# A change to a kernel

A Trainium2 kernel in raw Bass for eight cores. Each change is traced through the code before it is run; then its result is given, and at the end why.

## The inputs

From the reference program:

~~~python
kernel_name = 'mk_seq_postln_d1_jaxref_1024_683f3a'
def setup_inputs(seed: int = 0):
    np.random.seed(seed)
    _w = jnp.asarray
    def _L0_attn_setup():
        import jax, jax.numpy as jnp
        import numpy as np
        DIM = 1024
        NUM_HEADS = 16
        NUM_KV_HEADS = 2
        HEAD_DIM = DIM // NUM_HEADS
        REPEATS = NUM_HEADS // NUM_KV_HEADS
        WINDOW = 256
        HALF = WINDOW // 2
        BATCH, SEQ = (2, 2048)
        key = jax.random.key(seed)
        ks = jax.random.split(key, 9)
        sc = 1.0 / np.sqrt(DIM)
        return {'x': jax.random.normal(ks[0], (BATCH, SEQ, DIM), jnp.float32), 'Wq': jax.random.normal(ks[1], (DIM, NUM_HEADS * HEAD_DIM), jnp.float32) * sc, 'bq': jax.random.normal(ks[2], (NUM_HEADS * HEAD_DIM,), jnp.float32) * 0.01, 'Wk': jax.random.normal(ks[3], (DIM, NUM_KV_HEADS * HEAD_DIM), jnp.float32) * sc, 'bk': jax.random.normal(ks[4], (NUM_KV_HEADS * HEAD_DIM,), jnp.float32) * 0.01, 'Wv': jax.random.normal(ks[5], (DIM, NUM_KV_HEADS * HEAD_DIM), jnp.float32) * sc, 'bv': jax.random.normal(ks[6], (NUM_KV_HEADS * HEAD_DIM,), jnp.float32) * 0.01, 'Wo': jax.random.normal(ks[7], (DIM, DIM), jnp.float32) * sc, 'bo': jax.random.normal(ks[8], (DIM,), jnp.float32) * 0.01}
    _L0_attn_in = _L0_attn_setup()
    def _L0_ffn_setup():
        import jax, jax.numpy as jnp
        import numpy as np
        DIM = 1024
        def _reference_tuple_inner(x, W_r, W_k, W_v, mu_r, mu_k):
            B, T, C = x.shape
            x_prev = jnp.concatenate([jnp.zeros((B, 1, C), x.dtype), x[:, :-1, :]], axis=1)
            xr = mu_r * x + (1.0 - mu_r) * x_prev
            xk = mu_k * x + (1.0 - mu_k) * x_prev
            r = jax.nn.sigmoid(jnp.einsum('btc,dc->btd', xr, W_r))
            k = jnp.einsum('btc,dc->btd', xk, W_k)
            k_act = jnp.square(jax.nn.relu(k))
            out = r * jnp.einsum('btc,dc->btd', k_act, W_v)
            new_state = x[:, -1, :]
            return (out, new_state)
        key = jax.random.key(seed)
        ks = jax.random.split(key, 6)
        B, T, C = (8, 2048, DIM)
        x = jax.random.normal(ks[0], (B, T, C), dtype=jnp.float32)
        s = 1.0 / np.sqrt(C)
        W_r = jax.random.uniform(ks[1], (C, C), jnp.float32, -s, s)
        W_k = jax.random.uniform(ks[2], (C, C), jnp.float32, -s, s)
        W_v = jax.random.uniform(ks[3], (C, C), jnp.float32, -s, s)
        mu_r = jax.random.uniform(ks[4], (C,), jnp.float32)
        mu_k = jax.random.uniform(ks[5], (C,), jnp.float32)
        return {'x': x, 'W_r': W_r, 'W_k': W_k, 'W_v': W_v, 'mu_r': mu_r, 'mu_k': mu_k}
    _L0_ffn_in = _L0_ffn_setup()
    _d = {
        "L0_attn_x": _L0_attn_in["x"],
        "L0_attn_Wq": _L0_attn_in["Wq"],
        "L0_attn_bq": _L0_attn_in["bq"],
        "L0_attn_Wk": _L0_attn_in["Wk"],
        "L0_attn_bk": _L0_attn_in["bk"],
        "L0_attn_Wv": _L0_attn_in["Wv"],
        "L0_attn_bv": _L0_attn_in["bv"],
        "L0_attn_Wo": _L0_attn_in["Wo"],
        "L0_attn_bo": _L0_attn_in["bo"],
        "L0_ffn_W_r": _L0_ffn_in["W_r"],
        "L0_ffn_W_k": _L0_ffn_in["W_k"],
        "L0_ffn_W_v": _L0_ffn_in["W_v"],
        "L0_ffn_mu_r": _L0_ffn_in["mu_r"],
        "L0_ffn_mu_k": _L0_ffn_in["mu_k"],
    }
    _x0 = _d["L0_attn_x"]
    _d["L0_attn_x"] = jax.random.normal(jax.random.fold_in(jax.random.key(seed), 1), (4, 4096, 1024), dtype=_x0.dtype)
    del _x0
    return _d
~~~

## The kernel

This version passes the check below. Parts that the changes do not touch are left out, as marked.

~~~python
import numpy as np
import concourse.bass as bass
import concourse.mybir as mybir
from concourse.bass_utils import run_bass_kernel_spmd
from contextlib import ExitStack
F32 = mybir.dt.float32
BF16 = mybir.dt.bfloat16
AF = mybir.ActivationFunctionType
ALU = mybir.AluOpType
D = 1024
KC = 8
B_ = 4
S = 4096
T = 2048
NT = 16
NR = NT + 1
# ... lines 17 to 22 stand in the diff
HSTEP = 16
NSTEP = 8 * NT + 1
HROW = 2
NH = 4
F0 = 58
BIG = 1.0e30
def pos(t, i):
    n = 8 * t + i
    return n + (n >= HSTEP)
def step(n):
    if n == HSTEP:
        return None
    return divmod(n - (n > HSTEP), 8)
def row_tile(a):
    return a if a < HROW else a - 1
def q_group(t):
    return 0 if t < 2 else 1 + (t - 2) // 4
def key_group(t):
# ... lines 41 to 50 stand in the diff
AV_AT = {}
for _n, _t, _h in AV:
    AV_AT.setdefault(_n, []).append((_t, _h))
def row_last_av(a):
    return AV_INDEX[(None, 0)] if a == HROW else AV_INDEX[(row_tile(a), 1)]
def row_first_av(a):
    return AV_INDEX[(None, 0)] if a == HROW else AV_INDEX[(row_tile(a), 0)]
def plan_units():
    units, slots = [], {}
    def put(n, u):
        slots.setdefault(n, []).append(len(units))
        units.append(u)
    fixed = {}
    for a in range(NR):
        for b in range(2):
            fixed[o_slot(a) + b] = ("o", a, b)
    early = [("q", 0, dc) for dc in range(2, 8)] + [("K", 1, 0), ("V", 0, 0), ("V", 1, 0)]
    early += [("q", 1, dc) for dc in range(8)]
    for g in range(2, 5):
        early += [("K", g, 0), ("V", g, 0)] + [("q", g, dc) for dc in range(8)]
# ... lines 71 to 75 left out
    put(-1, ("K", 0, 0))
# ... lines 77 to 79 left out
    while early or ffn:
        if n in fixed:
            put(n, fixed[n])
        elif n < F0:
# ... lines 84 to 89 left out
            put(n, ffn.pop(0))
        n += 1
    assert not early
    return units, slots, n
UNITS, SLOT, NUNIT = plan_units()
# ... lines 95 to 101 stand in the diff
    DVE_COUNT.append((DVE_COUNT[-1] if DVE_COUNT else 0) + (_u[0] not in BY_ACT))
def slot_of(u):
    return UNIT_SLOT[INDEX[u]]
def mix_slot(h):
    return (52, 83, 115, 143)[h]
def mix_plan():
    at = {}
    for h in range(NH):
        ops = [("d", h, 0), ("d", h, 1)] + [("xk", h, c) for c in range(8)] + [("xr", h, c) for c in range(8)]
        rate = 2
        for k, op in enumerate(ops):
            at.setdefault(mix_slot(h) + k // rate, []).append(op)
        at.setdefault(mix_slot(h) + 18 // rate, []).append(("prev", h, 0))
    return at
MIX = mix_plan()
def y_slot(a):
    n = o_slot(a) + 5
    t = row_tile(a)
    if a > HROW and t % 4 == 0 and t:
        n = max(n, mix_slot(t // 4 - 1) + 10)
    if a > HROW and t % 4 == 1 and t > 4:
        n = max(n, mix_slot(t // 4 - 1) + 11)
    return n
def build_nc():
    nc = bass.Bass("TRN2", target_bir_lowering=False)
    st = ExitStack()
    def dram(name, shape, kind="ExternalInput"):
        return nc.dram_tensor(name, shape, F32, kind=kind)
    def sb(name, shape, dt=BF16):
        return st.enter_context(nc.sbuf_tensor(name, shape, dt))
    def sem(name):
        return st.enter_context(nc.semaphore(name))
    xt_in = [dram("xt%d" % g, [4, 128, 2 * XW[g]]) for g in range(5)]
    xres = dram("xres", [NR * 128, D])
    wq_in = dram("wq", [8, 128, D])
    wk_in = dram("wk", [128, D])
    wv_in = dram("wv", [128, D])
    wo_in = dram("wo", [KC, 128, D])
    wr_in = dram("wr", [KC, 128, D])
    wkf_in = dram("wkf", [KC, 128, D])
# ... lines 142 to 149 stand in the diff
    early = sb("early", [128, 4104])
    w16o = sb("w16o", [128, KC, D])
    w16r = sb("w16r", [128, KC, D])
    w16kf = sb("w16kf", [128, KC, D])
# ... lines 154 to 160 stand in the diff
    qh = sb("qh", [128, 64])
    ph = sb("ph", [128, 384])
    pth = sb("pth", [128, 3, 128])
    ao = sb("ao", [128, 2, 8, 128])
    zx = sb("zx", [128, 2, D], F32)
    yT = sb("yT", [128, KC, 528])
    krelu = sb("krelu", [128, 2, 512])
    zb = sb("zb", [128, 2, D], F32)
# ... lines 169 to 177 stand in the diff
    shal = sb("shal", [128, 2], F32)
    st1 = sb("st1", [128, 2, 12], F32)
# ... lines 180 to 186 stand in the diff
    w16k = early[:, 0:1024].rearrange("p (a b) -> p a b", b=128)
    w16v = early[:, 1024:2048].rearrange("p (a b) -> p a b", b=128)
    q0 = early[:, 2048:2048 + 8 * 257].rearrange("p (a b) -> p a b", b=257)
    dif = early[:, 0:4096].rearrange("p (a b) -> p a b", b=512)
    xk = bufx[:, 1, :].rearrange("p (a b) -> p a b", b=512)
# ... lines 192 to 198 stand in the diff
    d_wk, d_wv, d_wo = sem("d_wk"), sem("d_wv"), sem("d_wo")
    d_wr, d_wkf, d_wvf = sem("d_wr"), sem("d_wkf"), sem("d_wvf")
    d_wq = [sem("d_wq%d" % j) for j in range(8)]
    d_x0 = [sem("d_x0%d" % j) for j in range(4)]
    d_xt = [None] + [sem("d_xt%d" % g) for g in range(1, 5)]
# ... lines 204 to 224 stand in the diff
                e.wait_ge(s_ex, n - 1)
            if n == HSTEP:
                e.wait_ge(s_qh, 1)
                for g in range(2):
                    mm = e.matmul(psc[64 * g:64 * g + 64, 2 * (n % 2), 0:KB], qh[64 * g:64 * g + 64, :],
                                  k16[64 * g:64 * g + 64, 0:KB], start=True, stop=False,
                                  tile_position=(64 * g, 64 * g), skip_group_check=True)
                for g in range(2):
                    mm = masked(n, 0, g, g, 1)
                mm.then_inc(s_qk, 1)
                return
            t, i = step(n)
            if i == 0:
                e.wait_ge(s_ea, ACT_COUNT[INDEX[("K", key_group(t), 0)]])
            if t in (0, 2, 6, 10, 14):
                e.wait_ge(s_ea, ACT_COUNT[INDEX[("q", q_group(t), i)]])
            for x in range(2):
                for g in range(2):
                    s = g ^ x
                    lo = 128 * t + 64 * x
                    if t < 2:
                        q = q0[64 * g:64 * g + 64, i, 1 + lo:65 + lo]
                    else:
                        q = qy[64 * g:64 * g + 64, t, i, 64 * x:64 * x + 64]
                    mm = e.matmul(psc[64 * s:64 * s + 64, 2 * (n % 2) + x, 0:KB], q,
                                  k16[64 * g:64 * g + 64, 64 + lo:64 + lo + KB],
                                  start=True, stop=False, tile_position=(64 * g, 64 * s),
                                  skip_group_check=True)
            for x in range(2):
                for g in range(2):
                    mm = masked(n, x, g, g ^ x, 0)
            mm.then_inc(s_qk, 1)
        def unit(u):
            kind, a, b = UNITS[u]
            bank = u % 2
            if u >= 2:
                if UNITS[u - 2][0] in BY_ACT:
# ... lines 262 to 278 stand in the diff
                for kc in range(KC):
                    mm = e.matmul(pm[:, bank, 0:QHI[a] - QLO[a]],
                                  bufq[:, b, 128 * kc:128 * kc + 128],
                                  xt(a, kc, QLO[a], QHI[a]),
                                  start=(kc == 0), stop=(kc == KC - 1))
            elif kind == "o":
# ... lines 285 to 288 left out
                for kc in range(KC):
                    mm = e.matmul(pm[:, bank, :], ao[:, a % 2, kc, :], w16o[:, kc, 512 * b:512 * b + 512],
                                  start=(kc == 0), stop=(kc == KC - 1))
            elif kind == "k":
                if a == 0 and b == 0:
                    e.wait_ge(d_wkf, 128)
                for kc in range(KC):
                    if b == 0:
                        e.wait_ge(s_mix, 16 * a + kc + 1)
                    mm = e.matmul(pm[:, bank, :], w16kf[:, kc, 128 * b:128 * b + 128], xk[:, kc, :],
                                  start=(kc == 0), stop=(kc == KC - 1))
            elif kind == "r":
# ... lines 301 to 305 left out
                for kc in range(KC):
                    mm = e.matmul(pm[:, bank, :], xr[:, kc, 128 * t:128 * t + 128],
                                  w16r[:, kc, 512 * b:512 * b + 512],
                                  start=(kc == 0), stop=(kc == KC - 1))
            else:
                h, t = divmod(a, 4)
                if t == 0 and b == 0:
                    e.wait_ge(s_ka, 8 * h + 8)
                if a == 0 and b == 0:
                    e.wait_ge(d_wvf, 128)
                for kc in range(KC):
                    mm = e.matmul(pm[:, bank, :], kact[:, kc, 128 * t:128 * t + 128],
# ... lines 318 to 344 stand in the diff
                                  tile_position=(64 * x, 64 * g), skip_group_check=True)
# ... lines 346 to 352 stand in the diff
                             pth[:, 1 + k, 64 * g:64 * g + 64:8],
                             start=(k == 0), stop=False,
                             tile_position=(0, 64 * g), skip_group_check=True)
            for g in range(2):
                mm = e.matmul(po[64 * g:64 * g + 64, 0, 0:8], v16[64:128, 0, 64 * g:64 * g + 64],
                              pth[64:128, 0, 64 * g:64 * g + 64:8],
                              start=False, stop=True,
                              tile_position=(64, 64 * g), skip_group_check=True)
            mm.then_inc(s_av, 1)
        for u in SLOT[-1]:
            unit(u)
        e.wait_ge(d_mask, 16)
        e.wait_ge(d_ident, 16)
        scores(0)
        for n in range(NSLOT):
            if n + 1 < NSTEP:
# ... lines 369 to 374 stand in the diff
                else:
                    values(t, half)
    def scalar(e):
        e.add_instruction(mybir.InstLoadActFuncSet(
            name=nc.get_next_instruction_name(), act_func_set_id=0, ins=[], outs=[]))
        def exps(n):
            if n == HSTEP:
                e.wait_ge(s_mx, n + 1)
                e.activation(ph[:, 64:384], psc[:, 2 * (n % 2), 0:KB], AF.Exp,
                             bias=nmax[:, n % 4, 0:1],
# ... lines 385 to 392 stand in the diff
                                 bias=nmax[:, n % 4, x:x + 1],
                                 accum_out=sall[:, t % 2, 2 * i + x:2 * i + x + 1])
            a.then_inc(s_ex, 1)
        def evac(u):
            kind, a, b = UNITS[u]
            if kind not in BY_ACT:
# ... lines 399 to 422 stand in the diff
                        e.wait_ge(d_cols, 16)
                    e.activation(q0[:, b, :], src[:, 0:257], AF.Identity,
                                 bias=bq_s[:, b:b + 1]).then_inc(s_ea, 1)
                else:
                    w = QHI[a]
                    t0 = 2 + 4 * (a - 1)
                    e.activation(qy[:, t0:t0 + w // 128, b, :],
                                 src[:, 0:w].rearrange("p (t c) -> p t c", c=128),
                                 AF.Identity, bias=bq_s[:, b:b + 1]).then_inc(s_ea, 1)
            elif kind == "k":
                e.activation(krelu[:, b % 2, :], src, AF.Relu).then_inc(s_ea, 1)
            else:
                if a == 0 and b == 0:
                    e.wait_ge(s_mm, INDEX[("q", 4, 7)] + 1)
                if a >= 2 and b == 0:
                    e.wait_ge(s_ed, DVE_COUNT[INDEX[("v", a - 2, 1)]])
                e.activation(th[a % 2][:, 512 * b:512 * b + 512], src, AF.Tanh,
                             scale=0.5).then_inc(s_ea, 1)
        def square(h, dc):
            e.wait_ge(s_ea, ACT_COUNT[INDEX[("k", h, dc)]])
            if h >= 1 and dc == 0:
                e.wait_ge(s_mm, INDEX[("v", 4 * h - 1, 1)] + 1)
            if h == 0 and dc == 0:
                e.wait_ge(s_mm, INDEX[("q", 4, 7)] + 1)
            e.activation(kact[:, dc, :], krelu[:, dc % 2, :], AF.Square).then_inc(s_ka, 1)
        def ao_out(t, half):
            k = AV_INDEX[(t, half)]
            e.wait_ge(s_av, k + 1)
# ... lines 451 to 469 stand in the diff
            for t, half in AV_AT.get(n - 1, ()):
                ao_out(t, half)
            if n < NSTEP:
                exps(n)
            for u in SLOT.get(n - 1, ()):
                if UNITS[u][0] == "k":
                    square(UNITS[u][1], UNITS[u][2])
            for a in range(NR):
                if n == o_slot(a) + 2:
                    e.wait_ge(s_ed, DVE_COUNT[INDEX[("o", a, 1)]])
                    e.activation(y_place(a), zx[:, a % 2, :], AF.Square,
                                 accum_out=st1[:, a % 2, 2:3]).then_inc(s_sq1, 1)
                if n == o_slot(a) + 4:
                    e.wait_ge(s_ln1, a + 1)
                    e.activation(y_place(a), zx[:, a % 2, :], AF.Identity, scale=st1[:, a % 2, 8:9],
                                 bias=st1[:, a % 2, 9:10]).then_inc(s_y, 1)
            for r in range(NT):
                if n == slot_of(("v", r, 1)) + 1:
                    e.wait_ge(s_z2, r + 1)
                    e.activation(junk[:, :], zb[:, r % 2, :], AF.Square,
                                 accum_out=st2[:, r % 2, 2:3]).then_inc(s_sq2, 1)
                if n == slot_of(("v", r, 1)) + 3:
                    e.wait_ge(s_ln2, r + 1)
                    e.activation(zb[:, r % 2, :], zb[:, r % 2, :], AF.Identity,
                                 scale=st2[:, r % 2, 8:9],
                                 bias=st2[:, r % 2, 9:10]).then_inc(s_o, 1)
            for u in SLOT.get(n, ()):
# ... lines 497 to 509 stand in the diff
            e.tensor_reduce(nmax[:, n % 4, 0:b], psc[:, 2 * (n % 2):2 * (n % 2) + b, 0:KB],
                            mybir.AxisListType.X, ALU.max, negate=True).then_inc(s_mx, 1)
        def recip(t, j):
            e.wait_ge(s_ex, pos(t, 2 * j + 1) + 1)
            e.reciprocal(rall[:, t % 2, 4 * j:4 * j + 4], sall[:, t % 2, 4 * j:4 * j + 4]).then_inc(s_rc, 1)
        def norm(t, j, i):
            if i % 2 == 0:
                e.wait_ge(s_rc, 4 * t + j + 1)
            for x in range(2):
                p = p16[:, i, KB * x:KB * x + KB]
                op = e.tensor_scalar(p, p, rall[:, t % 2, 2 * i + x:2 * i + x + 1], None, ALU.mult)
            if i % 2 == 1:
                op.then_inc(s_nm, 1)
        def norm_halo():
            e.wait_ge(s_ex, HSTEP + 1)
            e.reciprocal(shal[:, 1:2], shal[:, 0:1]).then_inc(s_rch, 1)
            e.wait_ge(s_rch, 1)
            e.tensor_scalar(ph[:, 64:384], ph[:, 64:384], shal[:, 1:2], None, ALU.mult).then_inc(s_nmh, 1)
        def evac(u):
            kind, a, b = UNITS[u]
            if kind in BY_ACT:
# ... lines 531 to 540 stand in the diff
                e.wait_ge(s_ea, ACT_COUNT[INDEX[("r", a, b)]])
                if a >= 2 and b == 0:
                    e.wait_ge(d_out[a % 2], 16 * (a // 2))
                e.scalar_tensor_tensor(zb[:, a % 2, 512 * b:512 * b + 512],
                                       th[a % 2][:, 512 * b:512 * b + 512], 1.0, src,
                                       ALU.add, ALU.mult).then_inc(s_ed, 1)
                if b == 1:
                    e.wait_ge(s_ed, DVE_COUNT[u])
                    e.scalar_tensor_tensor(zb[:, a % 2, :], zb[:, a % 2, :], 0.5,
                                           qy[:, a, :, :].rearrange("p a b -> p (a b)"),
                                           ALU.mult, ALU.add,
                                           accum_out=st2[:, a % 2, 0:1]).then_inc(s_z2, 1)
        def mix(op, h, c):
            if op == "d":
                if c == 0:
                    for t in range(4):
                        e.wait_ge(d_yT[t], 16 * (h + 1))
                    if h == 0:
                        e.wait_ge(d_yh, 16)
                        e.wait_ge(s_mm, INDEX[("V", 4, 0)] + 1)
                        e.wait_ge(s_qk, pos(2, 0))
                e.tensor_tensor(dif[:, 4 * c:4 * c + 4, :], yT[:, 4 * c:4 * c + 4, 16:528],
                                yT[:, 4 * c:4 * c + 4, 15:527], ALU.subtract).then_inc(s_d, 1)
            elif op == "prev":
                e.wait_ge(s_mix, 16 * h + 16)
                e.tensor_copy(yT[:, :, 15:16], yT[:, :, 527:528]).then_inc(s_pc, 1)
            else:
                if op == "xk" and c in (0, 4):
                    e.wait_ge(s_d, 2 * h + 1 + c // 4)
                if c == 0:
                    last = [("q", 3, 7), ("k", h - 1, 7)] if op == "xk" else [("q", 4, 7), ("r", 4 * h - 1, 1)]
                    e.wait_ge(s_mm, INDEX[last[h >= 1]] + 1)
# ... lines 573 to 582 stand in the diff
                        recip(t, j)
                        norm(t, j, 2 * j)
                    if n == pos(t, 2 * j + 1) + 2:
                        norm(t, j, 2 * j + 1)
            if n == HSTEP - 4:
                e.wait_ge(s_ea, ACT_COUNT[INDEX[("q", 0, 7)]])
                e.tensor_copy(qh[:, :].rearrange("p (i r) -> p i r", r=8),
                              q0[:, :, 0:1].broadcast_to([128, 8, 8])).then_inc(s_qh, 1)
            if n == HSTEP + 1:
                norm_halo()
            for op in MIX.get(n, ()):
                mix(*op)
            for u in SLOT.get(n, ()):
                evac(u)
    def gpsimd(e):
        def x_piece(g, j):
            w = 2 * XW[g]
            e.dma_start(bufx[:, g % 2, w * j:w * j + w], xt_in[g].ap()[j]) \
                .then_inc(d_x0[j] if g == 0 else d_xt[g], 16)
        def wq_piece(j):
            e.dma_start(bufq[:, j, :], wq_in.ap()[j]).then_inc(d_wq[j], 16)
        e.dma_start(early[:, 0:1024], wk_in.ap()).then_inc(d_wk, 16)
# ... lines 605 to 607 left out
        e.dma_start(mask[:, :, :, :], mask_in.ap()).then_inc(d_mask, 16)
        e.dma_start(ident[:, :], ident_in.ap()).then_inc(d_ident, 16)
        for j in range(1, 4):
            wq_piece(j)
        e.dma_start(early[:, 1024:2048], wv_in.ap()).then_inc(d_wv, 16)
# ... lines 613 to 616 left out
        e.dma_start(bo_s[:, :], bo_in.ap()).then_inc(d_bo, 16)
        n_p = 0
        def small(ins):
            nonlocal n_p
            n_p += 1
            ins.then_inc(s_p, 1)
            e.wait_ge(s_p, n_p)
        def mean(stat, two):
            total = stat[:, 0:1]
            if two:
                small(e.tensor_tensor(stat[:, 3:4], stat[:, 0:1], stat[:, 1:2], ALU.add))
                total = stat[:, 3:4]
            small(e.tensor_scalar(stat[:, 4:5], total, -1.0 / D, 0.0, ALU.mult, ALU.add))
            small(e.tensor_tensor(stat[:, 5:6], stat[:, 4:5], stat[:, 4:5], ALU.mult))
        def rstd(stat, masked, done):
            small(e.tensor_scalar(stat[:, 6:7], stat[:, 2:3], 1.0 / D, 1e-5, ALU.mult, ALU.add))
            small(e.tensor_tensor(stat[:, 7:8], stat[:, 6:7], stat[:, 5:6], ALU.subtract))
            if masked:
                small(e.tensor_tensor(stat[:, 10:11], stat[:, 7:8], mhalf[:, :], ALU.pow))
                small(e.tensor_tensor(stat[:, 8:9], stat[:, 10:11], m_lo, ALU.mult))
# ... lines 637 to 652 stand in the diff
                if n == 8:
                    e.wait_ge(s_mm, INDEX[("V", 0, 0)] + 1)
# ... lines 655 to 662 stand in the diff
                x_piece(3, n - 19)
            if 23 <= n < 31:
                e.dma_start(w16kf[:, n - 23, :], wkf_in.ap()[n - 23]).then_inc(d_wkf, 16)
            if 34 <= n < 38:
                if n == 34:
                    e.wait_ge(s_mm, INDEX[("q", 2, 7)] + 1)
# ... lines 669 to 671 left out
            if 47 <= n < 55:
                e.dma_start(w16vf[:, n - 47, :], wvf_in.ap()[n - 47]).then_inc(d_wvf, 16)
            for a in range(NR):
                if n == o_slot(a) + 2:
                    e.wait_ge(s_ed, DVE_COUNT[INDEX[("o", a, 1)]])
# ... lines 677 to 684 stand in the diff
                    mean(st2[:, r % 2, :], False)
                    e.wait_ge(s_sq2, r + 1)
# ... lines 687 to 698 stand in the diff
                e.wait_ge(s_av, AV_INDEX[(t - 1, j // 2)] + 1)
            e.dma_start(pt[:, 2 * j:2 * j + 2, :, :].rearrange("p a c q -> p (a c) q"),
                        p16[:, 2 * j:2 * j + 2, :].rearrange("p a b -> p (a b)"),
                        transpose=True).then_inc(d_pt[j], 16)
# ... lines 703 to 710 stand in the diff
                e.wait_ge(s_pc, h)
# ... lines 712 to 728 stand in the diff
            for r in range(NT):
                if n == slot_of(("v", r, 1)) + 4:
                    e.wait_ge(s_o, r + 1)
                    e.dma_start(out.ap()[128 * r:128 * r + 128, :], zb[:, r % 2, :]) \
                        .then_inc(d_out[r % 2], 16)
        e.wait_ge(d_out[0], 16 * NT // 2)
        e.wait_ge(d_out[1], 16 * NT // 2)
    with nc.Block() as block:
        @block.sync
        def _(e):
            sync(e)
        @block.gpsimd
        def _(e):
            gpsimd(e)
        @block.tensor
        def _(e):
            tensor(e)
        @block.scalar
        def _(e):
            scalar(e)
        @block.vector
        def _(e):
            vector(e)
    st.close()
# ... lines 753 to 755 left out
def _get_nc():
    global _NC_CACHE
    if _NC_CACHE is None:
        _NC_CACHE = build_nc()
    return _NC_CACHE
def _by_chunks(w):
    return np.ascontiguousarray(w.reshape(KC, 128, w.shape[1]))
def _rows_first(w):
    n = w.shape[1]
    return np.ascontiguousarray(w.reshape(KC, 128, n).transpose(1, 0, 2))
def _host_inputs(L0_attn_x, L0_attn_Wq, L0_attn_bq, L0_attn_Wk, L0_attn_bk,
                 L0_attn_Wv, L0_attn_bv, L0_attn_Wo, L0_attn_bo,
                 L0_ffn_W_r, L0_ffn_W_k, L0_ffn_W_v, L0_ffn_mu_r, L0_ffn_mu_k):
    x = np.ascontiguousarray(np.asarray(L0_attn_x, dtype=np.float32))
    heads = np.array([h for i in range(8) for h in (i, 8 + i)])
    order = (heads[:, None] * 64 + np.arange(64)[None, :]).reshape(-1)
    wq = _rows_first(np.asarray(L0_attn_Wq, np.float32)[:, order])
    w = np.arange(KB)[None, :]
    masks = []
    for r in (np.arange(128)[:, None] % 64, np.full((128, 1), 63)):
        m = np.where((w >= r) & (w <= r + 255), 0.0, -BIG).reshape(128, 5, 64)
        masks.append(m[:, 0:5:4, :])
    shared = dict(
        wq=np.ascontiguousarray(wq.reshape(128, KC, 8, 128).transpose(2, 0, 1, 3)).reshape(8, 128, D),
        wk=_rows_first(np.asarray(L0_attn_Wk, np.float32)).reshape(128, D),
        wv=_rows_first(np.asarray(L0_attn_Wv, np.float32)).reshape(128, D),
        wo=_by_chunks(np.asarray(L0_attn_Wo, np.float32)[order, :]),
        wr=_by_chunks(np.asarray(L0_ffn_W_r, np.float32).T),
# ... lines 784 to 791 stand in the diff
    for core in range(8):
        b, h = divmod(core, 2)
        t0 = h * T
        lo = t0 - 192
        xp = np.zeros((XC, D), dtype=np.float32)
        s_lo, s_hi = max(lo, 0), min(lo + XC, S)
        xp[s_lo - lo:s_hi - lo, :] = x[b, s_lo:s_hi, :]
        xT = np.ascontiguousarray(xp.T).reshape(KC, 128, XC).transpose(1, 0, 2)
# ... lines 800 to 806 stand in the diff
        cols[:, 20:28] = np.asarray(L0_ffn_mu_k, np.float32).reshape(8, 128).T
        m = dict(shared)
        for g in range(5):
            xg = xT[:, :, XO[g]:XO[g] + XW[g]].reshape(128, 4, 2 * XW[g])
            m["xt%d" % g] = np.ascontiguousarray(xg.transpose(1, 0, 2))
        rows = [xp[192 + 128 * t:320 + 128 * t, :] for t in range(NT)]
        rows.insert(HROW, np.broadcast_to(xp[191:192, :], (128, D)))
        m["xres"] = np.ascontiguousarray(np.concatenate(rows, 0))
        m["cols"] = cols
        in_maps.append(m)
    return in_maps
def kernel(**inputs):
# ... lines 819 to 821 left out
    full = np.empty((B_, S, D), dtype=np.float32)
    for core in range(8):
        b, h = divmod(core, 2)
        full[b, h * T:(h + 1) * T, :] = np.asarray(res.results[core]["out"])
    return full
~~~

## The check

Each version is built for the chip and then run in the instruction-level simulator with its race detector on. The run must end, and the outputs must be finite and agree with the reference within bounds. A version can fail by a data race, a semaphore race, a deadlock, NaN or inf, wrong values, a read of memory that it has not written, or a refusal by the build. The simulator fills memory that was never written with NaN and refuses most reads of bytes that still belong to an earlier tile. The race detector takes semaphore waits and drains, with what follows from them, as order. Queue order serves between TensorE's matmuls and transposes, except in the row-tile case below; on another engine it does not order a compute instruction's write after an earlier compute instruction's read, whatever the distance. It also counts as data races, when nothing orders them, two engines on one PSUM bank and 32-partition quadrant, reads included; two matmuls from different row tiles of one tiling mode into one bank and quadrant; and two Pool instructions in which different Q7 cores both read or both write the same 16 partitions, the cores being counted from each operand's start partition. A wait on an engine's compute instruction covers its earlier compute instructions. Most reads of SBUF or PSUM bytes last written under another tensor's name are refused, padding included.

## Change 1, to the kernel above

~~~diff
--- before.py
+++ after.py
@@ -17,6 +17,8 @@
 XC = 2368
 XO = (0, 448, 960, 1472, 1984)
 XW = (448, 512, 512, 512, 384)
+VT = (4, 4, 4, 4, 3)
+TP = 6
 QLO = (191, 0, 0, 0, 0)
 QHI = (448, 512, 512, 512, 256)
 KB = 320
@@ -41,10 +43,18 @@
     return (t + 3) // 4
 def o_slot(a):
     if a <= HROW:
-        return (20, 23, 27)[a]
+        return (20, 23, 28)[a]
     return pos(row_tile(a), 7) + 8
+def zx_slot(a):
+    return 13 + 2 * a if a < 2 else o_slot(a - 2) + 5
 def av_slot(t, half):
     return pos(t, 4 * half + 3) + 5
+TPS = sorted([(pos(t, i) + 3, t, i) for t in range(TP) for i in range(8)]
+             + [(HSTEP + 2, None, 0)], key=lambda x: x[0])
+TP_INDEX = {(t, i): k for k, (_, t, i) in enumerate(TPS)}
+TP_AT = {}
+for _n, _t, _i in TPS:
+    TP_AT.setdefault(_n, []).append((_t, _i))
 AV = sorted([(av_slot(t, h), t, h) for t in range(NT) for h in range(2)] + [(HSTEP + 6, None, 0)],
             key=lambda x: x[0])
 AV_INDEX = {(t, h): k for k, (_, t, h) in enumerate(AV)}
@@ -95,7 +105,7 @@
 INDEX = {u: k for k, u in enumerate(UNITS)}
 UNIT_SLOT = {k: n for n, us in SLOT.items() for k in us}
 NSLOT = NUNIT + 8
-BY_ACT = "KVqkr"
+BY_ACT = "Kqkr"
 ACT_COUNT, DVE_COUNT = [], []
 for _u in UNITS:
     ACT_COUNT.append((ACT_COUNT[-1] if ACT_COUNT else 0) + (_u[0] in BY_ACT))
@@ -142,8 +152,9 @@
     wvf_in = dram("wvf", [KC, 128, D])
     cols_in = dram("cols", [128, 32])
     bo_in = dram("bo", [128, D])
+    bv_in = dram("bv", [128, 128])
     mask_in = dram("mask", [128, 2, 2, 64])
-    ident_in = dram("ident", [128, 64])
+    ident_in = dram("ident", [128, 128])
     out = dram("out", [T, D], "ExternalOutput")
     bufx = sb("bufx", [128, 2, 4096])
     bufq = sb("bufq", [128, 8, D])
@@ -154,7 +165,6 @@
     w16vf = sb("w16vf", [128, KC, D])
     qy = sb("qy", [128, NT, 8, 128])
     k16 = sb("k16", [128, XC])
-    vt = sb("vt", [128, 512])
     v16 = sb("v16", [128, 19, 128])
     p16 = sb("p16", [128, 8, 2 * KB])
     pt = sb("pt", [128, 8, 5, 128])
@@ -169,9 +179,10 @@
     junk = sb("junk", [128, D])
     bo_s = sb("bo_s", [128, D], F32)
     mask = sb("mask_s", [128, 2, 2, 64])
-    ident = sb("ident_s", [128, 64])
+    ident = sb("ident_s", [128, 128])
     cols = sb("cols_s", [128, 32], F32)
-    bkm = sb("bkm", [128, 4], F32)
+    bv_b = sb("bv_b", [128, 128], F32)
+    bkm = sb("bkm", [128, 2], F32)
     nmax = sb("nmax", [128, 4, 2], F32)
     sall = sb("sall", [128, 2, 16], F32)
     rall = sb("rall", [128, 2, 16], F32)
@@ -180,7 +191,8 @@
     st2 = sb("st2", [128, 2, 12], F32)
     mhalf = sb("mhalf", [128, 1], F32)
     psc = st.enter_context(nc.psum_tensor("psc", [128, 4, 512], F32))
-    po = st.enter_context(nc.psum_tensor("po", [128, 2, 512], F32))
+    po = st.enter_context(nc.psum_tensor("po", [128, 2, 256], F32))
+    ptp = st.enter_context(nc.psum_tensor("ptp", [128, 1024], BF16))
     pm = st.enter_context(nc.psum_tensor("pm", [128, 2, 512], F32))
     def xt(g, kc, lo, hi):
         return bufx[:, g % 2, kc * XW[g] + lo:kc * XW[g] + hi]
@@ -192,7 +204,7 @@
     xr = bufx[:, 0, :].rearrange("p (a b) -> p a b", b=512)
     kact = bufq[:, 0:4, :].rearrange("p a (b c) -> p (a b) c", c=512)
     th = [bufq[:, 4 + 2 * h:6 + 2 * h, :].bitcast(F32).rearrange("p a b -> p (a b)") for h in range(2)]
-    bq_s, bk_s, bv_s = cols[:, 0:8], cols[:, 8:9], cols[:, 9:10]
+    bq_s, bk_s = cols[:, 0:8], cols[:, 8:9]
     m_lo, m_hi = cols[:, 10:11], cols[:, 11:12]
     mur_s, muk_s = cols[:, 12:20], cols[:, 20:28]
     d_cols, d_mask, d_ident, d_bo = sem("d_cols"), sem("d_mask"), sem("d_ident"), sem("d_bo")
@@ -204,21 +216,22 @@
     d_xres = [sem("d_xres%d" % j) for j in range(2)]
     d_out = [sem("d_out%d" % j) for j in range(2)]
     d_pt = [sem("d_pt%d" % j) for j in range(4)]
-    d_pth, d_vt = sem("d_pth"), sem("d_vt")
+    d_bv = sem("d_bv")
     d_yT = [sem("d_yT%d" % j) for j in range(4)]
     d_yh = sem("d_yh")
-    s_qk, s_mm, s_av = sem("s_qk"), sem("s_mm"), sem("s_av")
+    s_qk, s_mm, s_av, s_tp = sem("s_qk"), sem("s_mm"), sem("s_av"), sem("s_tp")
     s_cst, s_mx, s_rc, s_nm = sem("s_cst"), sem("s_mx"), sem("s_rc"), sem("s_nm")
     s_rch, s_nmh, s_qh = sem("s_rch"), sem("s_nmh"), sem("s_qh")
+    s_te = sem("s_te")
     s_ed, s_z2, s_pc, s_d, s_mix = sem("s_ed"), sem("s_z2"), sem("s_pc"), sem("s_d"), sem("s_mix")
     s_ex, s_ea, s_ao, s_sq1 = sem("s_ex"), sem("s_ea"), sem("s_ao"), sem("s_sq1")
     s_y, s_ka, s_sq2, s_o = sem("s_y"), sem("s_ka"), sem("s_sq2"), sem("s_o")
-    s_p, s_ln1, s_ln2 = sem("s_p"), sem("s_ln1"), sem("s_ln2")
+    s_p, s_ln1, s_ln2, s_zx = sem("s_p"), sem("s_ln1"), sem("s_ln2"), sem("s_zx")
     def tensor(e):
         def masked(n, x, g, s, kind):
             edges = psc[64 * s:64 * s + 64, 2 * (n % 2) + x, 0:KB] \
                 .rearrange("p (c w) -> p c w", w=64)[:, 0:5:4, :]
-            return e.matmul(edges, ident[64 * g:64 * g + 64, :], mask[64 * g:64 * g + 64, kind, :, :],
+            return e.matmul(edges, ident[64 * g:64 * g + 64, 64 * g:64 * g + 64], mask[64 * g:64 * g + 64, kind, :, :],
                             start=False, stop=True, tile_position=(64 * g, 64 * s), skip_group_check=True)
         def scores(n):
             if n >= 2:
@@ -262,17 +275,27 @@
                     e.wait_ge(s_ea, ACT_COUNT[u - 2])
                 else:
                     e.wait_ge(s_ed, DVE_COUNT[u - 2])
-            if kind in "KV":
-                w, w_sem = (w16k, d_wk) if kind == "K" else (w16v, d_wv)
-                if kind == "K" and a >= 1:
+            if kind == "K":
+                if a >= 1:
                     e.wait_ge(d_xt[a], 64)
+                else:
+                    e.wait_ge(d_wk, 16)
+                for kc in range(KC):
+                    if a == 0 and kc % 2 == 0:
+                        e.wait_ge(d_x0[kc // 2], 16)
+                    mm = e.matmul(pm[:, bank, 0:XW[a]], w16k[:, kc, :], xt(a, kc, 0, XW[a]),
+                                  start=(kc == 0), stop=(kc == KC - 1))
+            elif kind == "V":
                 if a == 0:
-                    e.wait_ge(w_sem, 16)
-                for kc in range(KC):
-                    if a == 0 and kind == "K" and kc % 2 == 0:
-                        e.wait_ge(d_x0[kc // 2], 16)
-                    mm = e.matmul(pm[:, bank, 0:XW[a]], w[:, kc, :], xt(a, kc, 0, XW[a]),
-                                  start=(kc == 0), stop=(kc == KC - 1))
+                    e.wait_ge(d_wv, 16)
+                    for kc in range(KC):
+                        e.matmul(pm[64:128, bank, 0:128], xt(0, kc, 0, 64), w16v[:, kc, :],
+                                 start=(kc == 0), stop=(kc == KC - 1), tile_position=(0, 64))
+                for j in range(a == 0, VT[a]):
+                    lo = 128 * j - 64 * (a == 0)
+                    for kc in range(KC):
+                        mm = e.matmul(pm[:, bank, 128 * j:128 * j + 128], xt(a, kc, lo, lo + 128),
+                                      w16v[:, kc, :], start=(kc == 0), stop=(kc == KC - 1))
             elif kind == "q":
                 if a == 0:
                     e.wait_ge(d_wq[b], 16)
@@ -318,27 +341,41 @@
                                   w16vf[:, kc, 512 * b:512 * b + 512],
                                   start=(kc == 0), stop=(kc == KC - 1))
             mm.then_inc(s_mm, 1)
+        def p_chunks(t, i):
+            k = TP_INDEX[(t, i)]
+            if k >= 1:
+                e.wait_ge(s_te, k)
+            if t is None:
+                e.wait_ge(s_nmh, 1)
+            else:
+                e.wait_ge(s_nm, 4 * t + i // 2 + 1)
+            p = ph if t is None else p16[:, i, :]
+            for c in range(3 if t is None else 5):
+                mm = e.transpose(ptp[:, 128 * c:128 * c + 128], p[:, 128 * c:128 * c + 128], ident[:, :])
+            mm.then_inc(s_tp, 1)
         def values(t, half):
             if AV_INDEX[(t, half)] >= 1:
                 e.wait_ge(s_ao, AV_INDEX[(t, half)])
-            e.wait_ge(d_pt[2 * half], 16 * (t + 1))
-            e.wait_ge(d_pt[2 * half + 1], 16 * (t + 1))
+            if t < TP:
+                e.wait_ge(s_te, TP_INDEX[(t, 4 * half + 3)] + 1)
+            else:
+                e.wait_ge(d_pt[2 * half], 16 * (t - TP + 1))
+                e.wait_ge(d_pt[2 * half + 1], 16 * (t - TP + 1))
             if half == 0:
-                e.wait_ge(d_vt, 16 * (min((t + 3) // 4, 4) + 1))
+                e.wait_ge(s_ed, DVE_COUNT[INDEX[("V", min((t + 3) // 4, 4), 0)]])
             pairs = slice(4 * half, 4 * half + 4)
             for x in range(2):
                 for k in range(2):
                     for g in range(2):
                         s = g ^ x
-                        e.matmul(po[64 * g:64 * g + 64, x, 0:256],
+                        e.matmul(po[64 * g:64 * g + 64, x, :],
                                  v16[:, t + 1 + x + k, 64 * g:64 * g + 64],
                                  pt[:, pairs, 3 * x + k, 64 * s:64 * s + 64],
                                  start=(k == 0), stop=False,
                                  tile_position=(0, 64 * g), skip_group_check=True)
-            for x in range(2):
                 for g in range(2):
                     s = g ^ x
-                    mm = e.matmul(po[64 * g:64 * g + 64, x, 0:256],
+                    mm = e.matmul(po[64 * g:64 * g + 64, x, :],
                                   v16[64 * x:64 * x + 64, t + 3 - 2 * x, 64 * g:64 * g + 64],
                                   pt[64 * x:64 * x + 64, pairs, 2, 64 * s:64 * s + 64],
                                   start=False, stop=True,
@@ -346,7 +383,7 @@
             mm.then_inc(s_av, 1)
         def values_halo():
             e.wait_ge(s_ao, AV_INDEX[(None, 0)])
-            e.wait_ge(d_pth, 16)
+            e.wait_ge(s_te, TP_INDEX[(None, 0)] + 1)
             for k in range(2):
                 for g in range(2):
                     e.matmul(po[64 * g:64 * g + 64, 0, 0:8], v16[:, 1 + k, 64 * g:64 * g + 64],
@@ -369,6 +406,8 @@
                 scores(n + 1)
             for u in SLOT.get(n, ()):
                 unit(u)
+            for t, i in TP_AT.get(n, ()):
+                p_chunks(t, i)
             for t, half in AV_AT.get(n, ()):
                 if t is None:
                     values_halo()
@@ -385,8 +424,10 @@
                              accum_out=shal[:, 0:1]).then_inc(s_ex, 1)
                 return
             t, i = step(n)
-            if t >= 1 and i % 2 == 0:
-                e.wait_ge(d_pt[i // 2], 16 * t)
+            if 1 <= t <= TP and i % 2 == 0:
+                e.wait_ge(s_tp, TP_INDEX[(t - 1, i + 1)] + 1)
+            elif t > TP and i % 2 == 0:
+                e.wait_ge(d_pt[i // 2], 16 * (t - TP))
             e.wait_ge(s_mx, n + 1)
             for x in range(2):
                 a = e.activation(p16[:, i, KB * x:KB * x + KB], psc[:, 2 * (n % 2) + x, 0:KB], AF.Exp,
@@ -399,24 +440,20 @@
                 return
             src = pm[:, u % 2, :]
             e.wait_ge(s_mm, u + 1)
-            if kind in "KV":
-                if a == 0 and kind == "K":
+            if kind == "K":
+                if a == 0:
                     e.wait_ge(s_cst, 1)
-                if a >= 1 and kind == "V":
-                    e.wait_ge(d_vt, 16 * a)
-                dst = k16[:, XO[a]:XO[a] + XW[a]] if kind == "K" else vt[:, 64 * (a == 0):64 * (a == 0) + XW[a]]
-                bias = bk_s if kind == "K" else bv_s
-                edge = bkm[:, 0:2] if kind == "K" else bkm[:, 2:4]
+                dst = k16[:, XO[a]:XO[a] + XW[a]]
                 if a == 0:
-                    e.activation(dst[:, 0:192], src[:, 0:192], AF.Identity, bias=edge[:, 0:1])
+                    e.activation(dst[:, 0:192], src[:, 0:192], AF.Identity, bias=bkm[:, 0:1])
                     e.activation(dst[:, 192:448], src[:, 192:448], AF.Identity,
-                                 bias=bias).then_inc(s_ea, 1)
+                                 bias=bk_s).then_inc(s_ea, 1)
                 elif a == 4:
-                    e.activation(dst[:, 0:256], src[:, 0:256], AF.Identity, bias=bias)
+                    e.activation(dst[:, 0:256], src[:, 0:256], AF.Identity, bias=bk_s)
                     e.activation(dst[:, 256:384], src[:, 256:384], AF.Identity,
-                                 bias=edge[:, 1:2]).then_inc(s_ea, 1)
+                                 bias=bkm[:, 1:2]).then_inc(s_ea, 1)
                 else:
-                    e.activation(dst, src, AF.Identity, bias=bias).then_inc(s_ea, 1)
+                    e.activation(dst, src, AF.Identity, bias=bk_s).then_inc(s_ea, 1)
             elif kind == "q":
                 if a == 0:
                     if b == 0:
@@ -451,19 +488,16 @@
             a = HROW if t is None else t + (t >= HROW)
             if a >= 2 and half == 0:
                 e.wait_ge(s_mm, INDEX[("o", a - 2, 1)] + 1)
-            if a == HROW + 2 and half == 0:
-                e.wait_ge(d_yh, 16)
             if t is None:
                 e.activation(ao[:, a % 2, :, :],
                              po[:, 0, 0:8].unsqueeze(2).broadcast_to([128, 8, 128]),
                              AF.Copy).then_inc(s_ao, 1)
                 return
             e.activation(ao[:, a % 2, 4 * half:4 * half + 4, :].rearrange("p i (x q) -> p x i q", q=64),
-                         po[:, :, 0:256].rearrange("p x (i q) -> p x i q", q=64),
+                         po[:, :, :].rearrange("p x (i q) -> p x i q", q=64),
                          AF.Copy).then_inc(s_ao, 1)
         def y_place(a):
-            where = ao[:, a % 2, :, :] if a == HROW else qy[:, row_tile(a), :, :]
-            return where.rearrange("p a b -> p (a b)")
+            return junk[:, :] if a == HROW else qy[:, row_tile(a), :, :].rearrange("p a b -> p (a b)")
         for u in SLOT[-1]:
             evac(u)
         for n in range(NSLOT):
@@ -497,13 +531,10 @@
                 evac(u)
     def vector(e):
         e.memset(mhalf[:, :], -0.5)
-        e.memset(vt[:, 0:64], 0.0)
         e.memset(ph[:, 0:64], 0.0)
         e.wait_ge(d_cols, 16)
         e.tensor_tensor(bkm[:, 0:1], bk_s, m_lo, ALU.mult)
-        e.tensor_tensor(bkm[:, 1:2], bk_s, m_hi, ALU.mult)
-        e.tensor_tensor(bkm[:, 2:3], bv_s, m_lo, ALU.mult)
-        e.tensor_tensor(bkm[:, 3:4], bv_s, m_hi, ALU.mult).then_inc(s_cst, 1)
+        e.tensor_tensor(bkm[:, 1:2], bk_s, m_hi, ALU.mult).then_inc(s_cst, 1)
         def maxima(n):
             e.wait_ge(s_qk, n + 1)
             b = 1 if n == HSTEP else 2
@@ -531,10 +562,28 @@
                 return
             src = pm[:, u % 2, :]
             e.wait_ge(s_mm, u + 1)
-            if kind == "o":
+            if kind == "V":
+                def rows(p0, j0, j1, m):
+                    w = 128 * (j1 - j0)
+                    return e.scalar_tensor_tensor(
+                        v16[p0:128, 4 * a + j0:4 * a + j1, :],
+                        bv_b[p0:128, :].unsqueeze(1).broadcast_to([128 - p0, j1 - j0, 128]), m,
+                        src[p0:128, 128 * j0:128 * j0 + w].rearrange("p (j d) -> p j d", d=128),
+                        ALU.mult, ALU.add)
+                if a == 0:
+                    e.wait_ge(d_bv, 16)
+                    rows(64, 0, 1, m_lo[64:128, :])
+                    rows(0, 1, 2, m_lo)
+                    rows(0, 2, 4, 1.0).then_inc(s_ed, 1)
+                elif a == 4:
+                    rows(0, 0, 2, 1.0)
+                    rows(0, 2, 3, m_hi).then_inc(s_ed, 1)
+                else:
+                    rows(0, 0, 4, 1.0).then_inc(s_ed, 1)
+            elif kind == "o":
                 z = zx[:, a % 2, 512 * b:512 * b + 512]
                 if b == 0:
-                    e.wait_ge(d_xres[a % 2], 16 * (a // 2 + 1))
+                    e.wait_ge(s_zx, a + 1)
                 e.scalar_tensor_tensor(z, src, 1.0, z, ALU.mult, ALU.add,
                                        accum_out=st1[:, a % 2, b:b + 1]).then_inc(s_ed, 1)
             else:
@@ -573,10 +622,20 @@
                 dst, mu = (xk, muk_s) if op == "xk" else (xr, mur_s)
                 e.scalar_tensor_tensor(dst[:, c, :], dif[:, c, :], mu[:, c:c + 1],
                                        yT[:, c, 15:527], ALU.mult, ALU.add).then_inc(s_mix, 1)
+        def p_out(t, i):
+            k = TP_INDEX[(t, i)]
+            e.wait_ge(s_tp, k + 1)
+            if t is not None and t >= 1:
+                e.wait_ge(s_av, AV_INDEX[(t - 1, i // 4)] + 1)
+            dst = pth if t is None else pt[:, i, :, :]
+            last = 3 if t is None else 5
+            e.tensor_copy(dst[:, :, :], ptp[:, 0:128 * last].rearrange("p (c q) -> p c q", q=128)).then_inc(s_te, 1)
         maxima(0)
         for n in range(NSLOT):
             if n + 1 < NSTEP:
                 maxima(n + 1)
+            for t, i in TP_AT.get(n - 1, ()):
+                p_out(t, i)
             for t in range(NT):
                 for j in range(4):
                     if n == pos(t, 2 * j + 1) + 1:
@@ -637,16 +696,11 @@
             else:
                 small(e.tensor_tensor(stat[:, 8:9], stat[:, 7:8], mhalf[:, :], ALU.pow))
             e.tensor_tensor(stat[:, 9:10], stat[:, 4:5], stat[:, 8:9], ALU.mult).then_inc(done, 1)
-        n_b = 0
-        def residual(a):
-            nonlocal n_b
-            if a >= 2:
-                e.wait_ge(s_y, a - 1)
+        def add_bias(a):
             if a == 0:
                 e.wait_ge(d_bo, 16)
-            small(e.tensor_copy(zx[:, a % 2, :], bo_s[:, :]))
-            e.dma_start(zx[:, a % 2, :], xres.ap()[128 * a:128 * a + 128, :],
-                        accum_op=ALU.add).then_inc(d_xres[a % 2], 16)
+            e.wait_ge(d_xres[a % 2], 16 * (a // 2 + 1))
+            e.tensor_tensor(zx[:, a % 2, :], zx[:, a % 2, :], bo_s[:, :], ALU.add).then_inc(s_zx, 1)
         e.wait_ge(s_cst, 1)
         for n in range(NSLOT):
             if 8 <= n < 12:
@@ -655,8 +709,6 @@
                 x_piece(2, n - 8)
             if 11 <= n < 19:
                 e.dma_start(w16o[:, n - 11, :], wo_in.ap()[n - 11]).then_inc(d_wo, 16)
-            if n in (12, 14):
-                residual((n - 12) // 2)
             if 19 <= n < 23:
                 if n == 19:
                     e.wait_ge(s_mm, INDEX[("q", 1, 7)] + 1)
@@ -677,8 +729,8 @@
                     mean(st1[:, a % 2, :], True)
                     e.wait_ge(s_sq1, a + 1)
                     rstd(st1[:, a % 2, :], a == HROW, s_ln1)
-                if n == o_slot(a) + 5 and a + 2 < NR:
-                    residual(a + 2)
+                if n == zx_slot(a) + 2:
+                    add_bias(a)
             for r in range(NT):
                 if n == slot_of(("v", r, 1)) + 1:
                     e.wait_ge(s_z2, r + 1)
@@ -687,12 +739,7 @@
                     rstd(st2[:, r % 2, :], False, s_ln2)
     def sync(e):
         e.dma_start(cols[:, :], cols_in.ap()).then_inc(d_cols, 16)
-        def v_transpose(g):
-            e.wait_ge(s_ea, ACT_COUNT[INDEX[("V", g, 0)]])
-            w = 384 if g == 4 else 512
-            if g == 0:
-                e.wait_ge(s_cst, 1)
-            e.dma_start(v16[:, 4 * g:4 * g + w // 128, :], vt[:, 0:w], transpose=True).then_inc(d_vt, 16)
+        e.dma_start(bv_b[:, :], bv_in.ap()).then_inc(d_bv, 16)
         def p_transpose(t, j):
             e.wait_ge(s_nm, 4 * t + j + 1)
             if t >= 1:
@@ -703,8 +750,7 @@
         def y_transpose(a):
             e.wait_ge(s_y, a + 1)
             if a == HROW:
-                e.dma_start(yT[:, :, 0:16], ao[0:16, a % 2, :, :].rearrange("p a b -> p (a b)"),
-                            transpose=True).then_inc(d_yh, 16)
+                e.dma_start(yT[:, :, 0:16], junk[0:16, :], transpose=True).then_inc(d_yh, 16)
                 return
             h, t = divmod(row_tile(a), 4)
             if h >= 1 and t == 0:
@@ -712,17 +758,18 @@
             e.dma_start(yT[:, :, 16 + 128 * t:144 + 128 * t],
                         qy[:, row_tile(a), :, :].rearrange("p a b -> p (a b)"),
                         transpose=True).then_inc(d_yT[t], 16)
+        def residual(a):
+            if a >= 2:
+                e.wait_ge(s_y, a - 1)
+            e.dma_start(zx[:, a % 2, :], xres.ap()[128 * a:128 * a + 128, :]).then_inc(d_xres[a % 2], 16)
         for n in range(NSLOT):
-            for t in range(NT):
+            for a in range(NR):
+                if n == zx_slot(a):
+                    residual(a)
+            for t in range(TP, NT):
                 for j in range(4):
                     if n == pos(t, 2 * j + 1) + 2:
                         p_transpose(t, j)
-            if n == HSTEP + 1:
-                e.wait_ge(s_nmh, 1)
-                e.dma_start(pth[:, :, :], ph[:, :], transpose=True).then_inc(d_pth, 16)
-            for u in SLOT.get(n - 1, ()):
-                if UNITS[u][0] == "V":
-                    v_transpose(UNITS[u][1])
             for a in range(NR):
                 if n == y_slot(a):
                     y_transpose(a)
@@ -784,8 +831,9 @@
         wkf=_by_chunks(np.asarray(L0_ffn_W_k, np.float32).T),
         wvf=_by_chunks(np.asarray(L0_ffn_W_v, np.float32).T),
         bo=np.ascontiguousarray(np.broadcast_to(np.asarray(L0_attn_bo, np.float32)[None, :], (128, D))),
+        bv=np.ascontiguousarray(np.broadcast_to(np.asarray(L0_attn_bv, np.float32)[None, :], (128, 128))),
         mask=np.stack(masks, 1).astype(np.float32),
-        ident=np.tile(np.eye(64, dtype=np.float32), (2, 1)),
+        ident=np.eye(128, dtype=np.float32),
     )
     bq = np.asarray(L0_attn_bq, np.float32)[order].reshape(8, 128).T
     in_maps = []
@@ -800,7 +848,6 @@
         cols = np.zeros((128, 32), dtype=np.float32)
         cols[:, 0:8] = bq
         cols[:, 8] = np.asarray(L0_attn_bk, np.float32)
-        cols[:, 9] = np.asarray(L0_attn_bv, np.float32)
         cols[:, 10] = 0.0 if h == 0 else 1.0
         cols[:, 11] = 1.0 if h == 0 else 0.0
         cols[:, 12:20] = np.asarray(L0_ffn_mu_r, np.float32).reshape(8, 128).T
~~~

### Trace

**Step 1, the hunks in order.**
- `VT`, `TP = 6`: chunk counts for V; tiles 0 to 5 take a new path for the transposes of p.
- `o_slot` third value goes from 27 to 28; new `zx_slot`; new lists `TPS`, `TP_INDEX`, `TP_AT`.
- `BY_ACT` loses "V"; `ACT_COUNT` and `DVE_COUNT` shift accordingly.
- New inputs `bv` and `ident` [128,128]; `vt` removed; `bv_b` added; `bkm` shrinks to 2 columns.
- PSUM: `po` becomes [128,2,256] F32; `ptp` [128,1024] BF16 is new.
- `bv_s` removed; `d_pth` and `d_vt` removed; `d_bv`, `s_tp`, `s_te`, `s_zx` added.
- TensorE: `masked` slices `ident`; V units give tokens by dims; `p_chunks` is new; `values` and `values_halo` have new waits and order.
- ScalarE: `exps` waits on `s_tp` for t up to 6; V evacuation is gone; the halo `y_place` goes to `junk`.
- VectorE: V evacuation with `rows`; `p_out`; wait on `s_zx`.
- GpSimd: `residual` becomes `add_bias`. SP: `residual` load, no V, halo or early p transposes.
- Host: `bv`, `ident`, `cols` column 9.

**Step 2, PSUM space.** `psc` takes four 2 KiB banks, `pm` two, `po` 2·256·4 = 2048 B, and `ptp` 1024·2 = 2048 B. That is eight banks. In SBUF `vt` frees 1024 B per partition against 512 B for `bv_b` and 128 B for `ident`, so nothing grows.

**Step 3, V layout.** For a = 0 the first group writes `pm[64:128, bank, 0:128]` from columns 0 to 64; j = 1, 2, 3 take lo = 64, 192, 320, ending at 448 = `XW[0]`. For a = 4, j = 0 to 2 ends at 384. Each group finishes before the next `start` clears the bank's bits, and cleared bits leave data alone. Is `v16[0:64, 0, :]`, now unwritten, ever read? `values` starts at chunk t+1 = 1, and the halo reads `v16[64:128, 0, ...]`. It is not read. The masks fit: chunks 0 and 1 cover tokens below 192 and take `m_lo`; chunk 18 starts at 2240 and takes `m_hi`. `rows` has one PSUM input, and its SBUF operands start in one quadrant. `bv_b` is awaited through `d_bv`, and `cols` through `d_cols`.

**Step 4, po in one bank.** For x = 0 the k groups and edges complete before x = 1's `start=True`, so the cleared bits hurt no open sum. Do the edges race? x = 0 uses row tile 0 and x = 1 row tile 64, in the same 64-by-64 mode, now in the same bank and quadrants. Between them stand x = 1's k matmuls, `tile_position=(0, 64 * g)` with 128 rows, covering both row tiles. Queue order with those should carry across, but this relies on transitivity; a small race risk remains.

**Step 5, p_chunks in early slots.** (0,0) sits at slot 0+3 = 3 and waits `s_nm` ≥ 1. VectorE gives that in slot pos(0,1)+2 = 3, after `maxima(4)`, whose `scores(4)` TensorE issues at the start of its slot 3. (0,1) at slot 4 waits `s_te` ≥ 1; `p_out(0,0)` runs in VectorE's slot 4 after `maxima(5)`, and `scores(5)` was issued at the start of TensorE's slot 4. With one chunk entry per slot, the loop closes each time.

**Step 6, can two entries share a slot?** pos(1,7): 8+7 = 15, and 15 >= 16 is false, so the slot is 15+3 = 18. The halo entry is `(HSTEP + 2, None, 0)`, slot 18. pos(2,0) = 17 gives slot 20. So slot 18 holds two entries. The sort is stable, with (1,7) first: `TP_INDEX[(1,7)]` = 15 and `TP_INDEX[(None,0)]` = 16.

**Step 7, slot 18 by hand.** TensorE's slot 18 issues `scores(19)`, bringing `s_qk` to 20, then its units, then `p_chunks(1,7)`. That one needs `s_te` ≥ 15 and `s_nm` ≥ 4+3+1 = 8. `p_out(1,6)` is in VectorE's slot 18 and `norm(1,3,7)` in slot 17, so both come, and `s_tp` reaches 16. Then `p_chunks(None, 0)` runs `e.wait_ge(s_te, k)` with k = 16. The sixteenth `s_te` increment is `p_out(1,7)`.

VectorE runs it under `TP_AT.get(n - 1, ())` with n - 1 = 18, hence in slot 19. Before that line stands `maxima(n + 1)`, which is `maxima(20)`: `e.wait_ge(s_qk, n + 1)` with value 21. The twenty-first `s_qk` increment is `scores(20)`, issued only at the start of TensorE's slot 19, behind the blocked wait.

TensorE waits for VectorE's slot 19, and VectorE waits for TensorE's slot 19.

**Step 8, is there another way out?** `s_te` is incremented only in `p_out`, and `p_out` is called only there. `s_qk` is incremented only in `scores`, called as `scores(0)` and `scores(n + 1)`. Waits on both engines are taken in program order. The halo's other wait, `s_nmh` ≥ 1, is met in VectorE's slot 17. Nothing breaks the cycle.

**Step 9, remaining places before slot 18.** `exps` for t = 1, i = 0 waits `s_tp` ≥ `TP_INDEX[(0,1)]`+1 = 2, given in slot 4, and runs in slot 8. `values(0,0)` in slot 8 waits `s_te` ≥ 4; `p_out(0,3)` comes in VectorE's slot 7. `p_out` for t ≥ 1 waits `s_av` of the earlier tile before overwriting `pt`. The transpose writes BF16 into `ptp` with unit step and even runs, which the Trainium skill's PSUM page states lands in place; VectorE may read BF16 from PSUM. `add_bias(0)` in slot 15 waits `d_xres[0]` from SP's slot 13. No fault here.

**Step 10, later places.** The halo row in `junk` is read by SP after `s_y`; the other writer of `junk` runs far later, after the "v" units. Not reached in any case.

**Step 11, weighing.** The cycle at slot 18 depends on program order and constants alone, so it holds on every schedule. The edge matmuls of step 4 could be flagged earlier, in slot 8, but the full-height matmuls between them make that unlikely. The forecast is a hang: TensorE on `s_te` ≥ 16, VectorE on `s_qk` ≥ 21.

Verdict before the run: it deadlocks (chance of passing: 3 in 100).

### Result

The version failed with a data race.

~~~text
PsumBankConflict: PSUM bank conflict (core 0): PE WRITE(po) and the earlier PE WRITE(po) both use PSUM bank 4, partitions 0-31, and nothing orders them: the earlier instruction is PE instruction #259 and engine PE is only synchronized with PE instructions through #217. PSUM collision: two Tensor Engine matmuls from different row tiles (stationary operands at SBUF partitions 0 and 64, tiling mode 64x64) write the same PSUM bank quadrant (partitions 0-63 and 0-63) without ordering. The PE array runs different row tiles of one tiling mode concurrently; on trn2 this is NRT error 1004 (PSUM_COLLISION) at 4 or more fp32 columns per matmul and silently wrong sums at 1-2 columns.
Prior Instruction I-1160 :  PE Matmult out=[dt.float32@po_set:[[512, 64], [1, 256]]] in=[dt.bfloat16@pt_set+256:[[5120, 64], [640, 4], [1, 64]], dt.bfloat16@v16_set+384:[[2432, 64], [1, 64]]] start_tensor_calc=False stop_tensor_calc=True tile_size=(64, 64) tile_position=(0, 0) 
Current Instruction I-1166 :  PE Matmult out=[dt.float32@po_set+256:[[512, 64], [1, 256]]] in=[dt.bfloat16@pt_set+328000:[[5120, 64], [640, 4], [1, 64]], dt.bfloat16@v16_set+155776:[[2432, 64], [1, 64]]] start_tensor_calc=False stop_tensor_calc=True tile_size=(64, 64) tile_position=(64, 0) 
~~~

## Why change 1 failed

Another version passed the same check. Against the failing version:

~~~diff
--- before.py
+++ after.py
@@ -50,7 +50,7 @@
 def av_slot(t, half):
     return pos(t, 4 * half + 3) + 5
 TPS = sorted([(pos(t, i) + 3, t, i) for t in range(TP) for i in range(8)]
-             + [(HSTEP + 2, None, 0)], key=lambda x: x[0])
+             + [(HSTEP + 3, None, 0)], key=lambda x: x[0])
 TP_INDEX = {(t, i): k for k, (_, t, i) in enumerate(TPS)}
 TP_AT = {}
 for _n, _t, _i in TPS:
@@ -219,7 +219,7 @@
     d_bv = sem("d_bv")
     d_yT = [sem("d_yT%d" % j) for j in range(4)]
     d_yh = sem("d_yh")
-    s_qk, s_mm, s_av, s_tp = sem("s_qk"), sem("s_mm"), sem("s_av"), sem("s_tp")
+    s_qk, s_mm, s_av, s_tp, s_c = sem("s_qk"), sem("s_mm"), sem("s_av"), sem("s_tp"), sem("s_c")
     s_cst, s_mx, s_rc, s_nm = sem("s_cst"), sem("s_mx"), sem("s_rc"), sem("s_nm")
     s_rch, s_nmh, s_qh = sem("s_rch"), sem("s_nmh"), sem("s_qh")
     s_te = sem("s_te")
@@ -373,6 +373,8 @@
                                  pt[:, pairs, 3 * x + k, 64 * s:64 * s + 64],
                                  start=(k == 0), stop=False,
                                  tile_position=(0, 64 * g), skip_group_check=True)
+                if x == 1:
+                    e.wait_ge(s_c, AV_INDEX[(t, half)] + (AV_INDEX[(t, half)] < AV_INDEX[(None, 0)]))
                 for g in range(2):
                     s = g ^ x
                     mm = e.matmul(po[64 * g:64 * g + 64, x, :],
@@ -380,6 +382,8 @@
                                   pt[64 * x:64 * x + 64, pairs, 2, 64 * s:64 * s + 64],
                                   start=False, stop=True,
                                   tile_position=(64 * x, 64 * g), skip_group_check=True)
+                if x == 0:
+                    mm.then_inc(s_c, 1)
             mm.then_inc(s_av, 1)
         def values_halo():
             e.wait_ge(s_ao, AV_INDEX[(None, 0)])
~~~

The message reports two TensorE writes into PSUM bank 4. The change shrinks `po` to `[128, 2, 256]` F32, 2048 B, so x = 0 and x = 1 share one bank.

In `values(0, 0)`, I-1160 is the x = 0, g = 0 edge matmul: `tile_position` (0, 0), `v16` chunk 3 (offset 384). I-1166 is x = 1, g = 0: position (64, 0), `v16` chunk 1 (155776 = 64·2432 + 128). Both write partitions 0 to 63 of `po`, in disjoint columns.

The deciding rule, in the task's check and the message: queue order does not serve between matmuls from different row tiles of one tiling mode into one bank and quadrant. The four full-height x = 1 matmuls between the pair did not count as order. In the passing kernel `po` was `[128, 2, 512]`, so each x had its own bank.

The repair adds `mm.then_inc(s_c, 1)` after the x = 0 edges and `e.wait_ge(s_c, ...)` before the x = 1 edges. Its target counts the regular `values` calls so far, leaving out the halo, so it waits for the row-tile-0 writes to complete: a cure.

The chip is unclear: the PSUM page says colliding row tiles raise 1004, but the TensorE page reports matmuls starting and ending in program order. Neither settles a pair separated by full-height matmuls.

The trace in hindsight. Step 4 found the exact pair but played it down to "a small race risk" with "Queue order with those should carry across". That ordering was assumed: the check's own text excepts row tiles from queue order, and the PSUM page leaves their synchronization to software. `tile_position=(64 * x, 64 * g)` beside the one-bank `po`, with no wait between x = 0 and x = 1, showed it before the run.

Step 11 then ranked the slot-18 hang above it. `values(0, 0)` runs in slot `pos(0, 3) + 5` = 8, and the conflict is there on every schedule, so it is met first.

The hang itself survives a recount: the halo's `p_chunks` in slot 18 waits `s_te` ≥ 16, the sixteenth increment follows `maxima(20)`, and that needs `scores(20)` from TensorE's slot 19. It was not run, since the race stopped the version first. The passing version lacks it: `HSTEP + 3` moves the entry to slot 19, after `scores(20)`.

To carry over. When a change packs two PSUM regions into one bank, list the matmuls' row tiles per bank and quadrant, and require a wait or an explicit drain between different row tiles of one tiling mode, even with full-height matmuls between them.
